# A change to a kernel

A Trainium2 kernel in raw Bass. Each change is traced through the code before it is run; then its result is given, and at the end why.

## The inputs

From the reference program:

~~~python
kernel_name = 'mk_early_fusion_d2_tok_img1024_r4_3d11f0'
~~~

The reference program's inputs, by name, type and shape:

~~~text
x: float32 [16, 3, 128, 128]
txt: float32 [16, 77, 256]
L0_tok_Wp: float32 [256, 768]
L0_tok_b: float32 [256]
L0_attn_Wq: float32 [256, 512]
L0_attn_Wkv: float32 [256, 1024]
L0_attn_Wo: float32 [512, 256]
L0_ffn_w_gate: float32 [256, 8]
L0_ffn_w_gate_up: float32 [8, 256, 2048]
L0_ffn_w_down: float32 [8, 1024, 256]
L1_attn_wq: float32 [256, 256]
L1_attn_wk: float32 [256, 256]
L1_attn_wv: float32 [256, 256]
L1_attn_wo_w: float32 [256, 256]
L1_attn_wo_b: float32 [256]
L1_ffn_attn_mask: bool [1024, 1024]
L1_ffn_Wg: float32 [256, 16]
L1_ffn_Wq: float32 [16, 256, 64]
L1_ffn_bq: float32 [16, 64]
L1_ffn_Wkv: float32 [16, 256, 128]
L1_ffn_bkv: float32 [16, 128]
L1_ffn_Wo: float32 [16, 64, 256]
L1_ffn_bo: float32 [256]
L1_ffn_ln_g: float32 [256]
L1_ffn_ln_b: float32 [256]
~~~

## The kernel

This version passes the check below. Parts that the changes do not touch are left out, as marked.

~~~python
import concourse.bass as bass
from concourse import mybir
from contextlib import ExitStack
IMAGES = 16
PATCHES = 64
TEXT = 77
SEQ = PATCHES + TEXT
D = 256
P = 128
KC = D // P
TILES = -(-IMAGES * SEQ // P)
ROWS = TILES * P
REST = SEQ - P
# ... lines 14 to 18 left out
HG = P // DH1
RQ = HG * REST
# ... lines 21 to 23 left out
EXPERTS = 8
# ... lines 25 to 30 left out
HF, DHF = 16, 64
POS = ROWS // IMAGES
GB = P // IMAGES
PAIRS = HF // 2
GROUPS = 3
GT = TILES // GROUPS
HT = GT // 2
EXPW = KC * 2 * F + FK * D
# ... lines 39 to 44 left out
class Count:
# ... lines 46 to 50 left out
    def enter(self, i, per):
        self.mark, self.per, self.off = self.n, per, i * per
    def leave(self, turns):
        assert self.n - self.mark == self.per, (self.n - self.mark, self.per)
        self.n, self.off = self.mark + self.per * turns, 0
def ds(start, size):
    return bass.ds(start, size)
# ... lines 58 to 60 left out
def fusion_kernel(nc, patches, txt, pos_table, row_vectors, w_tok, w_qkv0, w_o0, w_gate, w_gu, w_down,
                  w_qkv1, w_o1, rope, w_router, w_qkvf, b_qkvf, w_of, constants, out):
    f32, i32 = mybir.dt.float32, mybir.dt.int32
    ALU, ACT, X = mybir.AluOpType, mybir.ActivationFunctionType, mybir.AxisListType.X
    ctx = ExitStack()
    with ctx:
# ... lines 67 to 80 left out
        ao1_d = dram("attn1_scratch", [ROWS, D])
        x3_d = dram("x3_scratch", [ROWS, D])
        h3_d = dram("h3_scratch", [ROWS, D])
        aof_d = dram("aof_scratch", [POS * HF, D])
        psum = ctx.enter_context(nc.psum_tensor("psum", [P, 8, 512], f32))
        const = sb("const", [P, C_WIDTH])
        ident = const[:, C_IDENT:C_IDENT + P]
        tri = const[:, C_TRI:C_TRI + P]
        blockones = const[:, C_BLOCK:C_BLOCK + P]
# ... lines 90 to 97 left out
        rowv = sb("rowv", [P, 5, D])
        ones = sb("ones", [P, P])
        zeros = sb("zeros", [P, D])
        minus16 = sb("minus16", [P, 1])
        eps = sb("eps", [P, 1])
# ... lines 103 to 108 left out
        wexp = sb("wexp", [P, 2 * EXPW])
# ... lines 110 to 123 left out
        def S(name):
            if name not in sems:
                sems[name] = ctx.enter_context(nc.semaphore(name))
            return sems[name]
        def view(base, at, *shape):
            n = 1
            for x in shape:
                n *= x
            v = base[:, at:at + n]
            if len(shape) == 1:
                return v
            names = "abcd"[:len(shape)]
            return v.rearrange(f"p ({' '.join(names)}) -> p {' '.join(names)}", **dict(zip(names, shape)))
# ... lines 137 to 216 left out
        vraw = view(wexp, 4512, 2, 2 * HG * V1)
# ... lines 218 to 227 left out
        FIRST_AT, LAST_AT = (0, UNIT + 4 * REST), (4 * P, UNIT)
# ... lines 229 to 237 left out
        xg = view(big, TILES * D, TILES, D)
        xgs = view(wexp, 8960, GT, D)
        stg = view(work, 0, GT, 6)
        mvg = view(work, 40, GT, 2)
        rg = view(work, 56, GT)
        lg3 = view(work, 512, TILES, HF)
# ... lines 244 to 246 left out
        m3 = view(work, 1952, 3 * GB)
        sel = view(work, 1980, TILES, HF)
        selb = view(work, 2268, 2, GB, HF)
        sel_all = view(work, 2524, TILES, P)
        hgT = view(big, 2 * TILES * D, KC, HF, POS)
        x3T = view(work, 4828, 2, KC, P)
        wf = view(wexp, 0, 2, KC, 3, 2 * DHF)
        wof = view(wexp, 1536, 2, D)
        bf = view(wexp, 2048, PAIRS, 3)
# ... lines 256 to 262 stand in the diff
        rf = view(wexp, 4048, 2)
        aofm = view(wexp, 4052, 2, 2, D)
        aofr = view(wexp, 5076, 2, 2, D)
# ... lines 266 to 272 stand in the diff
            return bass.AP(rows_d.tensor, 0, [[D, POS], [SEQ * D, IMAGES], [1, D]])
        ROWS_X2, ROWS_X1, ROWS_A1, ROWS_X3 = (TILES * n for n in range(4))
        PRODUCT_O1, PRODUCT_ROUTER = (TILES * n for n in range(1, 3))
        RESIDUAL_3 = GT
        ROOT_3, ROOT_4, ROOT_5 = GROUPS, GROUPS + TILES // 2, 2 * GROUPS + TILES // 2
        YG_FROM = 32 * (TILES // RING)
        TOTALS, PROBS_T, CHOICES = 1, 2, 3
        W0_HIGH, EXP_GATES, EXP_HEADS = 1, 2, 3
        DID = {name: n + 1 for n, name in enumerate((
            "w0low_ready",
            "tables_ready",
            "gmix_ready",
            "ys_slot_ready",
            "v1_ones",
# ... lines 287 to 295 left out
        def _(sp):
            sp.dma_start(wtok_sb, w_tok).then_inc(S("tables_ld"), 16)
            sp.dma_start(posb, pos_table).then_inc(S("tables_ld"), 16)
            sp.dma_start(rowv[:, :, :], row_vectors).then_inc(S("tables_ld"), 16)
            with sp.Fori(0, IMAGES // 4) as i:
                for s in range(2):
                    t = 2 * i + s
                    sp.wait_ge(S("tok_ps"), t + 1)
                    sp.dma_start(pt[:, s, :, :], patches[ds(t, 1), :, :, :].rearrange("o p k n -> p (o k) n")).then_inc(S(f"pt_ld{s}"), 16)
# ... lines 305 to 309 left out
            sp.dma_start(wo_sb[:, :, :], w_o0).then_inc(S("weights_ld"), 16)
            sp.dma_start(wgate_sb[:, :, :], w_gate).then_inc(S("weights_ld"), 16)
            sp.dma_start(wrout_sb[:, :, :], w_router).then_inc(S("weights_ld"), 16)
            sp.dma_start(aof_d[SEQ * HF:POS * HF, :], zeros[0:(POS - SEQ) * HF, :]).then_inc(S("zero_st"), 16)
            with sp.Fori(0, TILES // 2) as i:
                for s in range(2):
                    t = 2 * i + s
                    sp.wait_ge(S("v0_ready"), t + 2)
                    sp.dma_start(v0_d[ds(t * P, P), :], vst[:, s, :]).then_inc(S(f"v0_st{s}"), 16)
# ... lines 319 to 321 left out
            sp.dma_start(wqkv1_sb, w_qkv1).then_inc(S("weights_ld"), 16)
            sp.dma_start(wo1_sb, w_o1).then_inc(S("weights_ld"), 16)
            sp.wait_ge(S("qkT_ready"), 2 * TILES + 2)
            for b in range(IMAGES):
# ... lines 326 to 329 left out
                sp.dma_start(vrest[:, s, :], v0_d[b * SEQ + P:b * SEQ + P + KR, :].unsqueeze(0).to_broadcast([CH0, KR, INNER])).then_inc(S(f"v0_ld{s}"), 16)
            sp.wait_ge(S("dve_did"), DID["tables_ready"])
            for e in range(EXPERTS):
                end = sp.value_load(pad_tab[0:1, e:e + 1], min_val=e * REGION, max_val=e * REGION + ROWS)
                sp.dma_start(xs_d[ds(end, P), :], zeros[:, :]).then_inc(S("zero_st"), 16)
            for r in range(RING):
                sp.wait_ge(S(f"xs_st{r}"), 32 * len(range(r, TILES, RING)))
            sp.wait_ge(S("zero_st"), 16 * (EXPERTS + 1))
            for j in range(SLOT_TILES):
# ... lines 339 to 341 left out
                sp.dma_start(xsl[:, s, :], xs_d[ds(row, P), :]).then_inc(S(f"xsl_ld{s}"), 16)
            with sp.Fori(0, TILES // 2) as i:
                for s in range(2):
                    t = 2 * i + s
                    sp.wait_ge(S("qkr_ready"), t + 1)
                    sp.dma_start(rp[:, s, :, :], rope[:, ds(t, 1), :, :].rearrange("p o k n -> p (o k) n")).then_inc(S(f"rp_ld{s}"), 16)
            for s in range(2):
                sp.wait_ge(S(f"v1_st{s}"), 16 * (TILES // 2 + 1))
            sp.wait_ge(S("vraw_zero"), 1)
            with sp.Fori(0, IMAGES // 2) as i:
                for s in range(2):
                    b = 2 * i + s
                    sp.wait_ge(S("pv1_ps"), b + 1)
                    sp.dma_start(v1m[:, s, :, :], v1_d[ds(b * SEQ, P), :].rearrange("p (h v) -> p h v", h=H1)).then_inc(S(f"v1_ld{s}"), 16)
                    sp.dma_start(vraw[0:RQ, s, :], v1_d[ds(b * SEQ + P, REST), :].unsqueeze(0).to_broadcast([HG, REST, H1 * V1])).then_inc(S(f"v1_ld{s}"), 16)
            for s in range(2):
                sp.wait_ge(S(f"a1_st{s}"), 16 * (IMAGES // 2 + 1))
                sp.wait_ge(S(f"a1r_st{s}"), 32 * (IMAGES // 2 + 1))
            sp.wait_ge(S("a1_pad"), 16)
            with sp.Fori(0, TILES // 2) as i:
                for s in range(2):
                    t = 2 * i + s
                    sp.wait_ge(S("rowsT_ps"), ROWS_A1 + t + 1)
                    sp.dma_start(a1T_in[:, s, :], ao1_d[ds(t * P, P), :]).then_inc(S(f"aT_ld{s}"), 16)
            with sp.Fori(0, GROUPS) as g:
                sp.wait_ge(S("x3_ready"), g + 1)
                sp.dma_start(x3_d[ds(g * GT * P, GT * P), :].rearrange("(t p) d -> p t d", p=P), x3[:, ds(g * GT, GT), :]).then_inc(S("x3_st"), 16)
            sp.wait_ge(S("x3_st"), 16 * GROUPS)
            for r in range(2):
                sp.sem_inc(S(f"xg_ld{r}"), 16 * HT)
            def load_rows(rows, rows_d, t, loaded):
                for n in range(HT):
                    sp.dma_start(rows[:, ds(t + n, 1), :].rearrange("p o d -> p (o d)"), by_position(rows_d)[ds((t + n) * GB, GB), :, :]).then_inc(loaded, 16)
            with sp.Fori(0, GROUPS) as g:
                for r in range(2):
                    sp.wait_ge(S(f"xg_ld{r}"), 16 * HT * (g + 1))
                    sp.sem_inc(S("passed"), 1)
                    load_rows(xg, x3_d, g * GT + r * HT, S(f"xg_ld{r}"))
            sp.wait_ge(S("h3_st"), 16)
            with sp.Fori(0, GROUPS) as g:
# ... lines 382 to 396 stand in the diff
            for r in range(2):
                sp.sem_inc(S(f"aofl_ld{r}"), 16)
            with sp.Fori(0, GROUPS) as g:
                for r in range(2):
# ... lines 401 to 406 stand in the diff
            nc.gpsimd.memset(ones[:, :], 1.0).then_inc(S("fills"), 1)
            nc.gpsimd.memset(minus16[:, :], -16.0).then_inc(S("fills"), 1)
            nc.gpsimd.memset(eps[:, :], 1e-5).then_inc(S("fills"), 1)
            def scatter(t):
                pool.wait_ge(S("slot_ready"), t + 1)
                for k in range(2):
                    nc.gpsimd.indirect_dma_start(xs_d, bass.IndirectOffsetOnAxis(slot[:, t, k:k + 1], 0), xn2(t), None).then_inc(S(f"xs_st{t % RING}"), 16)
            for n, (at, w_) in enumerate(((0, w_gu[0, :, 0:2048]), (2048, w_gu[0, :, 2048:4096]), (4096, w_down[0, :, :]))):
                pool.wait_ge(S("v0_ps"), 2 * n + 1)
                nc.gpsimd.dma_start(wraw0[:, at:at + 2048], w_).then_inc(S("wexp_ld"), 16)
# ... lines 417 to 424 left out
            for e in range(1, EXPERTS):
                at = ((e + 1) % 2) * EXPW
# ... lines 427 to 431 left out
                nc.gpsimd.tensor_copy(f32r(whigh[:, at:at + EXPW]), wraw).then_inc(S("split"), 1)
                pool.wait_ge(S("split"), e + 3)
                nc.gpsimd.tensor_tensor(f32r(wlow[:, at:at + EXPW]), wraw, whigh[:, at:at + EXPW], ALU.subtract).then_inc(S("wexp_ready"), 1)
# ... lines 435 to 440 left out
            for t in range(TILES):
                if t >= RING:
                    pool.wait_ge(S("combined"), t - RING + 1)
                for k in range(2):
                    nc.gpsimd.indirect_dma_start(yg[:, k, t, :], None, ys_d, bass.IndirectOffsetOnAxis(ys_slot[:, t, k:k + 1], 0)).then_inc(S(f"xs_st{t % RING}"), 16)
            pool.wait_ge(S("qkT1_ready"), 5)
            nc.gpsimd.memset(vraw, 0.0).then_inc(S("vraw_zero"), 1)
            with pool.Fori(0, IMAGES // 2) as i:
                for s in range(2):
                    b = 2 * i + s
                    pool.wait_ge(S("qkT1_ready"), b + 5)
                    pool.wait_ge(S("sr_ps"), b + 1)
                    nc.gpsimd.tensor_copy(q1[:, s, :, :], qkT1[:, 0:2, ds(b * SEQ, P)])
                    for g in range(2):
                        nc.gpsimd.tensor_tensor(kblk[:, s, g, :, :], qkT1[:, 2 + g, ds(b * SEQ, SEQ)].unsqueeze(1).to_broadcast([P, HG, SEQ]),
                                                headmask.unsqueeze(2).to_broadcast([P, HG, SEQ]), ALU.mult)
                    for g in range(2):
                        m = nc.gpsimd.tensor_tensor(qblk[:, s, g, :].rearrange("p (h i) -> p h i", h=HG),
                                                    qkT1[:, g, ds(b * SEQ + P, REST)].unsqueeze(1).to_broadcast([P, HG, REST]),
                                                    headmask.unsqueeze(2).to_broadcast([P, HG, REST]), ALU.mult)
                    m.then_inc(S("q1_ready"), 1)
                    pool.wait_ge(S(f"v1_ld{s}"), 32 * (i + 1))
                    pool.wait_ge(S("pv1_ps"), b + 1)
                    nc.gpsimd.tensor_tensor(vdiag[:, s, :, :, :], vraw[:, s, :].rearrange("p (g h v) -> p g h v", g=2, h=HG),
                                            restmask.unsqueeze(1).unsqueeze(3).to_broadcast([P, 2, HG, V1]), ALU.mult).then_inc(S("vdiag_ready"), 1)
            pool.wait_ge(S("xn1_ready"), TILES)
            nc.gpsimd.tensor_tensor(h[:, :, :], h[:, :, :], rowv[:, 1, :].unsqueeze(1).to_broadcast([P, TILES, D]), ALU.add).then_inc(S("h_bias"), 1)
            with pool.Fori(0, GROUPS) as g:
                pool.wait_ge(S("x3_ready"), g + 1)
                nc.gpsimd.tensor_tensor(h[:, ds(g * GT, GT), :], h[:, ds(g * GT, GT), :], rowv[:, 4, :].unsqueeze(1).to_broadcast([P, GT, D]), ALU.add).then_inc(S("h3_ready"), 1)
            pool.wait_ge(S("rowsT_ps"), ROWS_X3 + TILES + 2)
            with pool.Fori(0, GROUPS) as g:
                for n in range(GT):
                    t = g * GT + n
                    pool.wait_ge(S("hg_ps"), t + 1)
                    nc.gpsimd.tensor_copy(xgs[:, n, :], xg[:, t, :]).then_inc(S("xgs_ready"), 1)
            pool.wait_ge(S("hgT_ready"), 2 * TILES + 4)
            with pool.Fori(0, PAIRS // 2) as i:
                for s in range(2):
# ... lines 480 to 490 stand in the diff
            act.dma_start(h0_img[:, PATCHES:SEQ, :], txt).then_inc(S("h0_st"), 16)
            act.wait_ge(S("fills"), 4)
            act.dma_start(h0_d[IMAGES * SEQ:ROWS, :], zeros[0:ROWS - IMAGES * SEQ, :]).then_inc(S("h0_st"), 16)
            act.dma_start(const[:, :], constants).then_inc(S("w0_ld"), 16)
            act.dma_start(wqkv_sb, w_qkv0).then_inc(S("w0_ld"), 16)
            for s in range(2):
                act.sem_inc(S(f"tok_st{s}"), 32)
            with act.Fori(0, IMAGES // 4) as i:
                for s in range(2):
                    t = 2 * i + s
                    act.wait_ge(S("tok_ready"), t + 3)
                    for r in range(2):
                        act.dma_start(h0_img[ds(2 * t + r, 1), 0:PATCHES, :].rearrange("o n d -> (o n) d"),
# ... lines 504 to 511 left out
            def root0(g):
                act.wait_ge(S("ln_stats"), g + 1)
                nc.scalar.activation(rstd[:, g * GT:(g + 1) * GT], mv[:, g * GT:(g + 1) * GT, 1], ACT.Sqrt).then_inc(S("ln_root"), 1)
# ... lines 515 to 523 left out
            def qkv_step(t, s, i, first=False, last=False):
# ... lines 525 to 535 left out
                nc.scalar.activation(snorm[:, s, :], ssum[:, s, :], ACT.Sqrt).then_inc(S("snorm_ready"), 1)
# ... lines 537 to 544 left out
            with act.Fori(2, TILES // 2 - 1) as i:
                qkv_step(2 * i + 1, 1, i)
                qkv_step(2 * i + 2, 0, i + 1)
            qkv_step(TILES - 1, 1, TILES // 2 - 1, last=True)
            keep_qkT(TILES - 1)
            act.wait_ge(S("fills"), 4)
            def exp0(b):
                s = b % 2
                if b >= 2:
                    act.wait_ge(S("v0_ps"), b - 1)
                act.wait_ge(S("s0_ps"), 2 * b + 1)
                nc.scalar.activation(view(pm[:, s, Q0:Q0 + S0], 0, 2, 3 * SEQ), psum[:, 2:4, 0:3 * SEQ], ACT.Exp,
                                     bias=minus16[:, :], scale=16.0).then_inc(S("p0_ready"), 1)
                act.wait_ge(S("s0_ps"), 2 * b + 2)
                nc.scalar.activation(view(pm[:, s, 0:Q0], 0, 2, 2 * SEQ), psum[:, 0:2, 0:2 * SEQ], ACT.Exp,
                                     bias=minus16[:, :], scale=16.0).then_inc(S("p0_ready"), 1)
# ... lines 561 to 565 left out
            def first_reciprocal(b):
# ... lines 567 to 570 left out
                nc.scalar.activation(r0[:, s, :, :], r0[:, s, :, :], ACT.Exp, scale=-1.0).then_inc(S("r0_ready"), 1)
            def root2(t):
                act.wait_ge(S("var2_ready"), t + 2)
                nc.scalar.activation(rstd[:, t:t + 2], mv[:, t:t + 2, 1], ACT.Ln, bias=eps[:, :]).then_inc(S("log_ready"), 1)
                act.wait_ge(S("log_ready"), logs.next())
                nc.scalar.activation(rstd[:, t:t + 2], rstd[:, t:t + 2], ACT.Exp, scale=-0.5).then_inc(S("root2_ready"), 2)
# ... lines 577 to 604 left out
            nc.scalar.activation(gmix, gmix, ACT.Exp).then_inc(S("act_did"), 1)
# ... lines 606 to 618 left out
            def keep_y(j, s, i):
# ... lines 620 to 623 left out
                act.dma_start(ys_d[ds(j * P, P), :], yst[:, s, :]).then_inc(S(f"ys_st{s}"), 16)
# ... lines 625 to 640 left out
            def root1(p_):
                act.wait_ge(S("ln_stats"), ROOT_3 + p_ + 1)
                nc.scalar.activation(rstd[:, 2 * p_:2 * p_ + 2], mv[:, 2 * p_:2 * p_ + 2, 1], ACT.Sqrt, bias=eps[:, :]).then_inc(S("ln_root"), 1)
            def norm1(t):
                act.wait_ge(S("scale_ready"), t // 2 + 1)
                if t >= 2:
                    act.wait_ge(S("rowsT_ps"), ROWS_X1 + t + 1)
                nc.scalar.activation(xn[:, t % 2, :], h[:, t, :], ACT.Identity, bias=mv[:, t, 0:1], scale=rstd[:, t:t + 1]).then_inc(S("xn1_ready"), 1)
            def keep_qkT1(t):
                act.wait_ge(S("qkT1_ps"), t + 3)
                nc.scalar.activation(qkT1[:, :, ds(t * P, P)], psum[:, 6, :].rearrange("p (k n) -> p k n", k=4), ACT.Copy).then_inc(S("qkT1_ready"), 1)
# ... lines 652 to 677 left out
            keep_qkT1(TILES - 1)
            for s in range(2):
                act.sem_inc(S(f"a1_st{s}"), 16)
                act.sem_inc(S(f"a1r_st{s}"), 32)
            act.sem_inc(S("wT_ready"), 2)
            act.dma_start(ao1_d[IMAGES * SEQ:ROWS, :], zeros[0:ROWS - IMAGES * SEQ, :]).then_inc(S("a1_pad"), 16)
            def exp1(b, s, u):
                act.wait_ge(S("s1_read"), 4 * b + u + 3)
                w = wts[:, s, u // 2, (u % 2) * UNIT:(u % 2 + 1) * UNIT]
                nc.scalar.activation(w, w, ACT.Exp, scale=DH1 ** -0.5).then_inc(S("p1_ready"), 1)
            def keep_wT(b, s, n):
                act.wait_ge(S("wT_ps"), 5 * b + n + 1)
# ... lines 690 to 694 left out
            def exp_rest(b):
                act.wait_ge(S("mr_ready"), b + 1)
                for g in range(2):
                    m = nc.scalar.activation(wr[0:RQ, g, :], psum[0:RQ, 7, g * SEQ:(g + 1) * SEQ], ACT.Exp, bias=mr[0:RQ, g:g + 1],
                                             scale=DH1 ** -0.5, accum_out=rr[0:RQ, g:g + 1])
# ... lines 700 to 705 left out
            def store_main(b, s):
                act.wait_ge(S("a1_ready"), b + 1)
                act.dma_start(ao1_d[ds(b * SEQ, P), :], a1m[:, s, :, :].rearrange("p h v -> p (h v)")).then_inc(S(f"a1_st{s}"), 16)
            def store_rest(b, s):
                act.wait_ge(S("a1r_ready"), b + 2)
                for g in range(2):
                    act.dma_start(ao1_d[ds(b * SEQ + P, REST), g * P:(g + 1) * P].rearrange("q (h d) -> h q d", h=HG), a1r[0:RQ, s, g, :]).then_inc(S(f"a1r_st{s}"), 16)
# ... lines 713 to 741 left out
            def root4(g):
                act.wait_ge(S("ln_stats"), ROOT_4 + g + 1)
                nc.scalar.activation(rg, mvg[:, :, 1], ACT.Sqrt).then_inc(S("ln_root"), 1)
# ... lines 745 to 758 left out
            act.wait_ge(S("h3_ready"), GROUPS)
            act.dma_start(h3_d.rearrange("(t p) d -> p t d", p=P), h[:, :, :]).then_inc(S("h3_st"), 16)
            act.wait_ge(S("dve_did"), DID["lg3_ready"])
            nc.scalar.activation(lg3, lg3, ACT.Exp).then_inc(S("act_did"), 1)
            act.sem_inc(S("hgT_ready"), 4)
            with act.Fori(0, TILES // 2) as i:
                for s in range(2):
                    t = 2 * i + s
                    act.wait_ge(S("hg_ps"), t + 5)
                    for k in range(KC):
                        nc.scalar.activation(hgT[:, k, :, ds(t * GB, GB)].rearrange("p h b -> p b h"),
# ... lines 770 to 803 stand in the diff
            def step(ins):
                ins.then_inc(S("dve_step"), 1)
                dve.wait_ge(S("dve_step"), c.next())
            def root_tiles(lo, hi, n):
                for t in range(lo, hi):
                    m = nc.vector.bn_aggr(mv[:, t, :], st6[:, t, :])
                step(m)
                step(nc.vector.tensor_scalar(mv[:, lo:hi, 1], mv[:, lo:hi, 1], 1e-5, None, ALU.add))
                dve.sem_inc(S("ln_stats"), 1)
                dve.wait_ge(S("ln_root"), n)
                step(nc.vector.reciprocal(rstd[:, lo:hi], rstd[:, lo:hi]))
            def normed(out_, t):
                return nc.vector.tensor_scalar(out_, h[:, t, :], mv[:, t, 0:1], rstd[:, ds(t, 1)], ALU.subtract, ALU.mult)
            dve.wait_ge(S("tables_ld"), 48)
            step(nc.vector.tensor_tensor(posb, posb, rowv[:, 0, :], ALU.add))
# ... lines 819 to 841 left out
            def low_x0T(t, s):
                dve.wait_ge(S("xT_ready"), t + 3)
                nc.vector.tensor_tensor(f32r(x0Tl[:, s, :, :]), psum[:, 5, 0:D].rearrange("p (k n) -> p k n", k=KC), xTh[:, s, :, :],
                                        ALU.subtract).then_inc(S("xTl_ready"), 1)
            def qk_step(t, s, ahead=2):
# ... lines 847 to 852 left out
                nc.vector.tensor_reduce(ssum[:, s, :], sq.rearrange("p (g d) -> p g d", d=DH0), X, ALU.add).then_inc(S("ssum_ready"), 1)
# ... lines 854 to 857 left out
                nc.vector.tensor_tensor(qkn[:, s, :].rearrange("p (g d) -> p g d", d=DH0),
                                        psum[:, 2 * s:2 * s + 2, :].rearrange("p a (g d) -> p (a g) d", d=DH0),
                                        snorm[:, s, :].unsqueeze(2).to_broadcast([P, 16, DH0]), ALU.mult).then_inc(S("qkn_ready"), 1)
# ... lines 861 to 914 left out
            def choose(t, n=2):
                rows, shape = slice(t, t + n), [P, n, EXPERTS]
# ... lines 917 to 929 left out
            def give_slots(t, n=2):
                rows = slice(t, t + n)
# ... lines 932 to 1082 left out
            def scale1(p_):
                rows = slice(2 * p_, 2 * p_ + 2)
                dve.wait_ge(S("ln_root"), ROOT_3 + p_ + 1)
                step(nc.vector.reciprocal(rstd[:, rows], rstd[:, rows]))
                nc.vector.scalar_tensor_tensor(out=mv[:, rows, 0], in0=mv[:, rows, 0], scalar=-1.0, in1=rstd[:, rows],
                                               op0=ALU.mult, op1=ALU.mult).then_inc(S("scale_ready"), 1)
# ... lines 1089 to 1136 left out
            def divide_main(b, s, turn):
# ... lines 1138 to 1141 left out
                nc.vector.tensor_tensor(a1m[:, s, :, :], pv[:, :, 0:DH1], rs1.unsqueeze(2).to_broadcast([P, H1, DH1]), ALU.mult).then_inc(S("a1_ready"), 1)
            def divide_rest(b, s, turn):
# ... lines 1144 to 1149 left out
                nc.vector.tensor_tensor(a1r[0:RQ, s, :, :], a1r[0:RQ, s, :, :], rr[0:RQ, :].unsqueeze(2).to_broadcast([RQ, 2, DH1]), ALU.mult).then_inc(S("a1r_ready"), 1)
            def image1_dve(b, s, turn, first=False, last=False):
# ... lines 1152 to 1156 left out
                if not last:
# ... lines 1158 to 1163 left out
            with dve.Fori(0, IMAGES // 2 - 1) as i:
                c.enter(i, 18)
                image1_dve(2 * i + 1, 1, i)
                image1_dve(2 * i + 2, 0, i + 1)
                c.leave(IMAGES // 2 - 1)
            image1_dve(IMAGES - 1, 1, IMAGES // 2 - 1, last=True)
            divide_main(IMAGES - 1, 1, IMAGES // 2 - 1)
            dve.wait_ge(S("h_bias"), 1)
            def group_root(before, g):
                dve.sem_inc(S("passed"), 1)
                for n in range(GT):
                    m = nc.vector.bn_aggr(mvg[:, n, :], stg[:, n, :])
                step(m)
                step(nc.vector.tensor_scalar(mvg[:, :, 1], mvg[:, :, 1], 1e-5, None, ALU.add))
                dve.sem_inc(S("ln_stats"), 1)
                dve.wait_ge(S("ln_root"), before + g + 1)
                step(nc.vector.reciprocal(rg, rg))
            with dve.Fori(0, GROUPS) as g:
                c.enter(g, 5)
# ... lines 1183 to 1188 left out
                for n in range(GT):
                    m = nc.vector.bn_stats(stg[:, n, :], h[:, g * GT + n, :])
# ... lines 1191 to 1197 left out
            with dve.Fori(0, GROUPS) as g:
                for n in range(GT):
                    t = g * GT + n
                    if n % HT == 0:
                        dve.wait_ge(S(f"xg_ld{n // HT}"), 16 * HT * (g + 2))
                    dve.wait_ge(S("rowsT_ps"), ROWS_X3 + t - 1)
                    nc.vector.tensor_copy(xgs[:, n, :], xg[:, t, :]).then_inc(S("xgs_ready"), 1)
# ... lines 1205 to 1234 left out
            step(nc.vector.tensor_copy(sel, psum[:, 6, 0:TILES * HF].rearrange("p (t h) -> p t h", h=HF)))
            dve.sem_inc(S("sel_all_ready"), 2)
            def select_tile(t, s):
                dve.wait_ge(S("hg_ps"), t + 3)
                nc.vector.tensor_tensor(selb[:, s, :, :], sel[:, t, :].unsqueeze(1).to_broadcast([P, GB, HF]),
                                        headmask.unsqueeze(2).to_broadcast([P, GB, HF]), ALU.mult).then_inc(S("selb_ready"), 1)
            def keep_selection(t, s):
                dve.wait_ge(S("hg_ps"), t + 5)
                nc.vector.tensor_copy(sel_all[:, t, :], psum[:, 2 + s, 0:P]).then_inc(S("sel_all_ready"), 1)
            select_tile(0, 0)
            with dve.Fori(0, TILES // 2 - 1) as i:
                for s in range(2):
                    select_tile(2 * i + s + 1, 1 - s)
                    keep_selection(2 * i + s, s)
            select_tile(TILES - 1, 1)
            keep_selection(TILES - 2, 0)
            keep_selection(TILES - 1, 1)
            dve.wait_ge(S("bf_ld"), 16)
            dve.sem_inc(S("vf_ready"), 2)
            dve.sem_inc(S("af_ready"), 1)
# ... lines 1255 to 1315 stand in the diff
            pe.wait_ge(S("tables_ld"), 48)
            with pe.Fori(0, IMAGES // 4) as i:
                for s in range(2):
# ... lines 1319 to 1379 left out
            def weights_of(s, ch, r):
                at = r * 2 * SEQ + ch * SEQ if ch < 2 else Q0 + r * 3 * SEQ + (ch - 2) * SEQ
                return pm[:, s, at:at + SEQ]
            def rest_of(s, r, lo, n):
                at = Q0 + r * 3 * SEQ + 2 * SEQ
# ... lines 1385 to 1524 left out
            before, ready, at = first, expert_of(1), place_of(1)
# ... lines 1526 to 1577 left out
            def transpose1(b, s, n):
# ... lines 1579 to 1582 left out
                if n < 4:
                    for hd in range(4):
                        at = FIRST_AT[n % 2] + hd * P
# ... lines 1586 to 1663 left out
            pe.wait_ge(S("weights_ld"), 16 * 3)
# ... lines 1665 to 1688 left out
            for n, rows in enumerate((P, P, 32)):
                m = nc.tensor.transpose(psum[:, 6, n * P:n * P + rows], oT[0:rows, n * P:(n + 1) * P], ident[0:rows, 0:rows])
# ... lines 1691 to 1694 left out
            with pe.Fori(0, GROUPS) as g:
                for n in range(GT):
# ... lines 1697 to 1700 left out
                    pe.wait_ge(S("hgT_ready"), 2 * t + 2)
                    selm = selb[:, s, :, :].rearrange("p b h -> p (b h)")
# ... lines 1703 to 1710 stand in the diff
                    for r in range(2):
                        for k in range(KC):
# ... lines 1713 to 1746 stand in the diff
    c = np.zeros((P, C_WIDTH), np.float32)
    r = np.arange(P)
    c[:, C_IDENT:C_IDENT + P] = np.eye(P)
    c[:, C_TRI:C_TRI + P] = r[:, None] < r[None, :]
    c[:, C_BLOCK:C_BLOCK + P] = r[:, None] // DHF == r[None, :] // DHF
# ... lines 1752 to 1755 left out
    c[:, C_REST:C_REST + 8] = (r[:, None] // REST == np.arange(8))
# ... lines 1757 to 1771 left out
def layouts(i):
# ... lines 1773 to 1785 left out
    bf = np.stack([i["L1_ffn_bq"], i["L1_ffn_bkv"][:, :DHF], i["L1_ffn_bkv"][:, DHF:]], 1)
    bf = bf.reshape(PAIRS, 2, 3, DHF).transpose(1, 3, 0, 2).reshape(P, PAIRS * 3)
    rowv = np.stack([i["L0_tok_b"], i["L1_attn_wo_b"], i["L1_ffn_bo"], i["L1_ffn_ln_g"], i["L1_ffn_ln_b"]])
# ... lines 1789 to 1814 left out
~~~

## The check

Each version is built for the chip and then run in the instruction-level simulator with its race detector on. The run must end, and the outputs must be finite and agree with the reference within bounds. A version can fail by a data race, a semaphore race, a deadlock, NaN or inf, wrong values, a read of memory that it has not written, or a refusal by the build. The simulator fills memory that was never written with NaN and refuses most reads of bytes that still belong to an earlier tile.

## Change 1, to the kernel above

~~~diff
--- before.py
+++ after.py
@@ -256,7 +256,7 @@
         hgp = view(wexp, 2072, 2, KC, 2, SEQ)
         qf = view(wexp, 3200, SEQ)
         kf = view(wexp, 3341, SEQ)
-        vf = view(wexp, 3482, SEQ)
+        vf = view(wexp, 10500, 2, SEQ)
         ef = view(wexp, 3623, SEQ)
         af = view(wexp, 3764, 2, SEQ)
         mf = view(wexp, 4046, 2)
@@ -266,7 +266,6 @@
         o1 = view(big, 0, GT, D)
         aofl = view(big, 2 * TILES * D, TILES, D)
         h3b = view(big, 3 * TILES * D, TILES, D)
-        sel_s = view(wexp, 7636, 2, P)
         AHEAD = 2
         LASTB = SEQ - (TILES - 1) * GB
         def by_position(rows_d):
@@ -382,15 +381,17 @@
                 for r in range(2):
                     load_rows(h3b, h3_d, g * GT + r * HT, S("h3b_ld"))
             sp.dma_start(bf, b_qkvf.rearrange("p (a b) -> p a b", a=PAIRS)).then_inc(S("bf_ld"), 16)
-            def load_pair(i, s):
-                p_ = 2 * i + s
+            def load_wf(p_):
                 sp.wait_ge(S("qkvf_ps"), p_ + 1)
-                sp.dma_start(wf[:, s, :, :, :].rearrange("p k x n -> p (k x n)"), w_qkvf[ds(p_, 1), :, :].rearrange("o p n -> p (o n)")).then_inc(S(f"wf_ld{s}"), 16)
+                sp.dma_start(wf[:, p_ % 2, :, :, :].rearrange("p k x n -> p (k x n)"), w_qkvf[p_, :, :]).then_inc(S(f"wf_ld{p_ % 2}"), 16)
+            def load_wof(p_):
                 sp.wait_ge(S("aof_ps"), 2 * p_ + 2)
-                sp.dma_start(wof[:, s, :], w_of[ds(p_, 1), :, :].rearrange("o p n -> p (o n)")).then_inc(S(f"wof_ld{s}"), 16)
-            with sp.Fori(0, PAIRS // 2) as i:
-                for s in range(2):
-                    load_pair(i, s)
+                sp.dma_start(wof[:, p_ % 2, :], w_of[p_, :, :]).then_inc(S(f"wof_ld{p_ % 2}"), 16)
+            load_wf(0)
+            for p_ in range(PAIRS):
+                if p_ + 1 < PAIRS:
+                    load_wf(p_ + 1)
+                load_wof(p_)
             for s in range(2):
                 sp.wait_ge(S(f"aof_st{s}"), 32 * (PAIRS // 2 + 1))
             sp.wait_ge(S("zero_st"), 16 * (EXPERTS + 1))
@@ -401,6 +402,14 @@
                     sp.wait_ge(S(f"aofl_ld{r}"), 16 * (g + 1))
                     sp.dma_start(aofl[:, ds(g * GT + r * HT, HT), :],
                                  aof_d[ds((g * GT + r * HT) * P, HT * P), :].rearrange("(n p) d -> p n d", p=P)).then_inc(S(f"aofl_ld{r}"), 16)
+            for t in range(TILES):
+                sp.wait_ge(S("out_ready"), t + 1)
+                if t < TILES - 1:
+                    sp.dma_start(out.rearrange("s b d -> b s d")[t * GB:(t + 1) * GB, :, :], o1[:, t % GT, :]).then_inc(S(f"out_st{t % 2}"), 16)
+                else:
+                    sp.dma_start(out.rearrange("s b d -> b s d")[SEQ - LASTB:SEQ, :, :], o1[0:LASTB * IMAGES, t % GT, :]).then_inc(S(f"out_st{t % 2}"), 16)
+            for s in range(2):
+                sp.wait_ge(S(f"out_st{s}"), 16 * (TILES // 2))
         @block.gpsimd
         def _(pool):
             nc.gpsimd.memset(zeros[:, :], 0.0).then_inc(S("fills"), 1)
@@ -480,11 +489,9 @@
                     p_ = 2 * i + s
                     pool.wait_ge(S("qkvf_ps"), p_ + 1)
                     nc.gpsimd.tensor_copy(hgp[:, s, :, :, :], hgT[:, :, ds(2 * p_, 2), 0:SEQ]).then_inc(S("hgp_ready"), 1)
-            with pool.Fori(0, TILES // 2) as i:
-                for s in range(2):
-                    t = 2 * i + s
-                    pool.wait_ge(S("yf_ps"), t + 1)
-                    nc.gpsimd.tensor_copy(sel_s[:, s, :], sel_all[:, t, :]).then_inc(S("sel_ready"), 1)
+            for t in range(TILES):
+                pool.wait_ge(S("o1_ready"), t + 1)
+                nc.gpsimd.tensor_tensor(o1[:, t % GT, :], o1[:, t % GT, :], h3b[:, t, :], ALU.add).then_inc(S("out_ready"), 1)
         @block.scalar
         def _(act):
             act.wait_ge(S("pt_ld1"), 16)
@@ -770,34 +777,35 @@
                                              psum[:, s, k * P:(k + 1) * P].rearrange("p (b h) -> p b h", b=GB), ACT.Copy).then_inc(S("hgT_ready"), 1)
             for s in range(2):
                 act.sem_inc(S(f"aof_st{s}"), 32)
-            with act.Fori(0, PAIRS // 2) as i:
-                for s in range(2):
-                    p_ = 2 * i + s
-                    act.wait_ge(S("mf_ready"), p_ + 1)
-                    act.wait_ge(S("af_ready"), p_ + 1)
-                    nc.scalar.activation(ef, psum[:, 2, 0:SEQ], ACT.Exp, bias=mf[:, s:s + 1], scale=DHF ** -0.5, accum_out=rf[:, s:s + 1]).then_inc(S("ef_ready"), 1)
-                    act.wait_ge(S("aof_ready"), 2 * p_ + 4)
-                    aof_bh = aof_d.rearrange("(b h) d -> b h d", h=HF)
-                    act.dma_start(aof_bh[0:P, ds(2 * p_, 2), :], aofm[:, s, :, :]).then_inc(S(f"aof_st{s}"), 16)
-                    act.dma_start(aof_bh[P:SEQ, ds(2 * p_, 2), :], aofr[0:REST, s, :, :]).then_inc(S(f"aof_st{s}"), 16)
-            out_bs = out.rearrange("s b d -> b s d")
-            for s in range(2):
-                act.sem_inc(S(f"out_st{s}"), 16)
-            def store_group(g, last=False):
-                act.wait_ge(S("ln_stats"), ROOT_5 + g + 1)
-                nc.scalar.activation(rg, mvg[:, :, 1], ACT.Sqrt).then_inc(S("ln_root"), 1)
-                for n in range(GT):
-                    t = g * GT + n
-                    act.wait_ge(S("o1_ready"), t + 5)
-                    if last and n == GT - 1:
-                        act.dma_start(out_bs[SEQ - LASTB:SEQ, :, :], o1[0:LASTB * IMAGES, n, :]).then_inc(S(f"out_st{n % 2}"), 16)
-                    else:
-                        act.dma_start(out_bs[ds(t * GB, GB), :, :], o1[:, n, :]).then_inc(S(f"out_st{n % 2}"), 16)
-            with act.Fori(0, GROUPS - 1) as g:
-                store_group(g)
-            store_group(GROUPS - 1, last=True)
-            for s in range(2):
-                act.wait_ge(S(f"out_st{s}"), 16 * (TILES // 2 + 1))
+            aof_bh = aof_d.rearrange("(b h) d -> b h d", h=HF)
+            def store_pair(p_):
+                s = p_ % 2
+                act.wait_ge(S("aof_ready"), 2 * p_ + 4)
+                act.dma_start(aof_bh[0:P, 2 * p_:2 * p_ + 2, :], aofm[:, s, :, :]).then_inc(S(f"aof_st{s}"), 16)
+                act.dma_start(aof_bh[P:SEQ, 2 * p_:2 * p_ + 2, :], aofr[0:REST, s, :, :]).then_inc(S(f"aof_st{s}"), 16)
+            for p_ in range(PAIRS):
+                s = p_ % 2
+                act.wait_ge(S("mf_ready"), p_ + 1)
+                act.wait_ge(S("af_ready"), p_ + 1)
+                nc.scalar.activation(ef, psum[:, 2 + s, 0:SEQ], ACT.Exp, bias=mf[:, s:s + 1], scale=DHF ** -0.5, accum_out=rf[:, s:s + 1]).then_inc(S("ef_ready"), 1)
+                if p_:
+                    store_pair(p_ - 1)
+            store_pair(PAIRS - 1)
+            def root5(p_):
+                act.wait_ge(S("ln_stats"), ROOT_5 + p_ + 1)
+                at = 2 * p_ % GT
+                nc.scalar.activation(rg[:, at:at + 2], mvg[:, at:at + 2, 1], ACT.Sqrt, bias=eps[:, :]).then_inc(S("ln_root"), 1)
+            def norm5(p_):
+                act.wait_ge(S("scale_ready"), TILES // 2 + p_ + 1)
+                for t in (2 * p_, 2 * p_ + 1):
+                    if t >= GT:
+                        act.wait_ge(S(f"out_st{t % 2}"), 16 * ((t - GT) // 2 + 1))
+                    nc.scalar.activation(o1[:, t % GT, :], psum[:, t % GT, 0:D], ACT.Identity, bias=mvg[:, t % GT, 0:1], scale=rg[:, t % GT:t % GT + 1]).then_inc(S("y_read"), 1)
+            root5(0)
+            for p_ in range(1, TILES // 2):
+                root5(p_)
+                norm5(p_ - 1)
+            norm5(TILES // 2 - 1)
         @block.vector
         def _(dve):
             c = Count()
@@ -1255,61 +1263,68 @@
             dve.sem_inc(S("aof_ready"), 2)
             def bias(p_, x):
                 return bf[:, ds(p_, 1), x:x + 1].rearrange("p a b -> p (a b)")
-            def add_biases(p_, s):
+            def add_biases(p_):
+                s = p_ % 2
                 dve.wait_ge(S("qkvf_ps"), p_ + 3)
                 qkv = psum[:, s, 0:3 * SEQ].rearrange("p (x n) -> p x n", x=3)
                 step(nc.vector.tensor_scalar(qf, qkv[:, 0, :], bias(p_, 0), None, ALU.add))
                 nc.vector.scalar_tensor_tensor(out=kf, in0=qkv[:, 1, :], scalar=bias(p_, 1), in1=qf, op0=ALU.add, op1=ALU.mult).then_inc(S("kf_ready"), 1)
-                nc.vector.tensor_scalar(vf, qkv[:, 2, :], bias(p_, 2), None, ALU.add).then_inc(S("vf_ready"), 1)
-            def weigh(p_, s):
+                nc.vector.tensor_scalar(vf[:, s, :], qkv[:, 2, :], bias(p_, 2), None, ALU.add).then_inc(S("vf_ready"), 1)
+            def best_of(p_):
+                s = p_ % 2
                 dve.wait_ge(S("attf_ps"), p_ + 1)
-                step(nc.vector.tensor_reduce(mf[:, s:s + 1], psum[:, 2, 0:SEQ], X, ALU.max))
+                step(nc.vector.tensor_reduce(mf[:, s:s + 1], psum[:, 2 + s, 0:SEQ], X, ALU.max))
                 nc.vector.tensor_scalar(mf[:, s:s + 1], mf[:, s:s + 1], -(DHF ** -0.5), None, ALU.mult).then_inc(S("mf_ready"), 1)
+            def weigh(p_):
+                s = p_ % 2
                 dve.wait_ge(S("ef_ready"), p_ + 1)
                 step(nc.vector.reciprocal(rf[:, s:s + 1], rf[:, s:s + 1]))
                 dve.wait_ge(S("vf_ready"), p_ + 3)
                 dve.wait_ge(S("aof_ps"), 2 * p_ + 2)
-                nc.vector.scalar_tensor_tensor(out=af[:, s, :], in0=ef, scalar=rf[:, s:s + 1], in1=vf, op0=ALU.mult, op1=ALU.mult).then_inc(S("af_ready"), 1)
-            def add_out_bias(p_, s, i):
-                dve.wait_ge(S(f"aof_st{s}"), 32 * (i + 1))
+                nc.vector.scalar_tensor_tensor(out=af[:, s, :], in0=ef, scalar=rf[:, s:s + 1], in1=vf[:, s, :], op0=ALU.mult, op1=ALU.mult).then_inc(S("af_ready"), 1)
+            def add_out_bias(p_):
+                s = p_ % 2
+                dve.wait_ge(S(f"aof_st{s}"), 32 * (p_ // 2 + 1))
                 for n, (o_, rows, bank) in enumerate(((aofm, P, 4), (aofr, REST, 6))):
                     dve.wait_ge(S("aof_ps"), 2 * p_ + n + 5)
                     nc.vector.tensor_tensor(o_[0:rows, s, :, :], psum[0:rows, bank:bank + 2, 0:D],
                                             rowv[0:rows, 2, :].unsqueeze(1).to_broadcast([rows, 2, D]), ALU.add).then_inc(S("aof_ready"), 1)
-            def pair_dve(p_, s, i, last=False):
-                weigh(p_, s)
-                if not last:
-                    dve.wait_ge(S("af_ready"), p_ + 2)
-                    add_biases(p_ + 1, 1 - s)
-                add_out_bias(p_, s, i)
-            add_biases(0, 0)
-            with dve.Fori(0, PAIRS // 2 - 1) as i:
-                c.enter(i, 6)
-                pair_dve(2 * i, 0, i)
-                pair_dve(2 * i + 1, 1, i)
-                c.leave(PAIRS // 2 - 1)
-            pair_dve(PAIRS - 2, 0, PAIRS // 2 - 1)
-            pair_dve(PAIRS - 1, 1, PAIRS // 2 - 1, last=True)
-            dve.sem_inc(S("y_read"), GT)
-            dve.sem_inc(S("o1_ready"), 4)
+            add_biases(0)
+            for p_ in range(PAIRS):
+                best_of(p_)
+                if p_ + 1 < PAIRS:
+                    add_biases(p_ + 1)
+                if p_:
+                    add_out_bias(p_ - 1)
+                weigh(p_)
+            add_out_bias(PAIRS - 1)
+            dve.wait_ge(S("af_ready"), PAIRS + 1)
             dve.wait_ge(S("h3b_ld"), 16 * TILES)
-            with dve.Fori(0, GROUPS) as g:
-                c.enter(g, 4)
-                for n in range(GT):
-                    dve.wait_ge(S("yf_ps"), g * GT + n + 3)
-                    m = nc.vector.bn_stats(stg[:, n, :], psum[:, n, 0:D])
+            def stats5(p_):
+                for t in (2 * p_, 2 * p_ + 1):
+                    dve.wait_ge(S("yf_ps"), t + 1)
+                    m = nc.vector.bn_stats(stg[:, t % GT, :], psum[:, t % GT, 0:D])
                 step(m)
-                group_root(ROOT_5, g)
-                for s in range(2):
-                    dve.wait_ge(S(f"out_st{s}"), 16 * HT * g + 16)
-                for n in range(GT):
-                    nc.vector.scalar_tensor_tensor(out=o1[:, n, :], in0=psum[:, n, 0:D], scalar=mvg[:, n, 0:1], in1=rowv[:, 3, :],
-                                                   op0=ALU.subtract, op1=ALU.mult).then_inc(S("y_read"), 1)
-                dve.wait_ge(S("y_read"), (g + 2) * GT)
-                for n in range(GT):
-                    nc.vector.scalar_tensor_tensor(out=o1[:, n, :], in0=o1[:, n, :], scalar=rg[:, n:n + 1], in1=h3b[:, g * GT + n, :],
-                                                   op0=ALU.mult, op1=ALU.add).then_inc(S("o1_ready"), 1)
-                c.leave(GROUPS)
+                for t in (2 * p_, 2 * p_ + 1):
+                    m = nc.vector.bn_aggr(mvg[:, t % GT, :], stg[:, t % GT, :])
+                m.then_inc(S("ln_stats"), 1)
+            def scale5(p_):
+                rows = slice(2 * p_ % GT, 2 * p_ % GT + 2)
+                dve.wait_ge(S("ln_root"), ROOT_5 + p_ + 1)
+                step(nc.vector.reciprocal(rg[:, rows], rg[:, rows]))
+                nc.vector.scalar_tensor_tensor(out=mvg[:, rows, 0], in0=mvg[:, rows, 0], scalar=-1.0, in1=rg[:, rows],
+                                               op0=ALU.mult, op1=ALU.mult).then_inc(S("scale_ready"), 1)
+            def gain5(p_):
+                for t in (2 * p_, 2 * p_ + 1):
+                    dve.wait_ge(S("y_read"), t + 1)
+                    nc.vector.tensor_tensor(o1[:, t % GT, :], o1[:, t % GT, :], rowv[:, 3, :], ALU.mult).then_inc(S("o1_ready"), 1)
+            for p_ in range(TILES // 2 + 2):
+                if p_ < TILES // 2:
+                    stats5(p_)
+                if 1 <= p_ <= TILES // 2:
+                    scale5(p_ - 1)
+                if p_ >= 2:
+                    gain5(p_ - 2)
         @block.tensor
         def _(pe):
             pe.sem_inc(S("tok_ps"), 2)
@@ -1703,8 +1718,9 @@
                     for k in range(KC):
                         nc.tensor.matmul(psum[:, s, k * P:(k + 1) * P], xgs[:, n, k * P:(k + 1) * P], selm, start=True, stop=True)
                     nc.tensor.transpose(psum[:, 2 + s, 0:P], selm, ident).then_inc(S("hg_ps"), 1)
-            def qkvf_pair(p_, s, i):
-                pe.wait_ge(S(f"wf_ld{s}"), 16 * (i + 1))
+            def qkvf_pair(p_):
+                s = p_ % 2
+                pe.wait_ge(S(f"wf_ld{s}"), 16 * (p_ // 2 + 1))
                 pe.wait_ge(S("hgp_ready"), p_ + 1)
                 pe.wait_ge(S("vf_ready"), p_ + 1)
                 for x in range(3):
@@ -1713,34 +1729,32 @@
                             m = nc.tensor.matmul(psum[64 * r:64 * r + 64, s, x * SEQ:(x + 1) * SEQ], wf[:, s, k, x, 64 * r:64 * r + 64], hgp[:, s, k, r, :],
                                                  start=(k == 0), stop=(k == KC - 1))
                 m.then_inc(S("qkvf_ps"), 1)
-            def pair_pe(p_, s, i, i_next, last=False):
-                pe.wait_ge(S("kf_ready"), p_ + 1)
-                nc.tensor.matmul(psum[:, 2, 0:SEQ], blockones, kf, start=True, stop=True).then_inc(S("attf_ps"), 1)
-                if not last:
-                    qkvf_pair(p_ + 1, 1 - s, i_next)
-                pe.wait_ge(S(f"wof_ld{s}"), 16 * (i + 1))
+            def heads_out(p_):
+                s = p_ % 2
+                pe.wait_ge(S(f"wof_ld{s}"), 16 * (p_ // 2 + 1))
                 pe.wait_ge(S("af_ready"), p_ + 2)
                 pe.wait_ge(S("aof_ready"), 2 * p_ + 2)
                 for lo, n, bank in ((0, P, 4), (P, REST, 6)):
                     for r in range(2):
                         m = nc.tensor.matmul(psum[0:n, bank + r, 0:D], af[64 * r:64 * r + 64, s, lo:lo + n], wof[64 * r:64 * r + 64, s, :], start=True, stop=True)
                     m.then_inc(S("aof_ps"), 1)
-            qkvf_pair(0, 0, 0)
-            with pe.Fori(0, PAIRS // 2 - 1) as i:
-                pair_pe(2 * i, 0, i, i)
-                pair_pe(2 * i + 1, 1, i, i + 1)
-            pair_pe(PAIRS - 2, 0, PAIRS // 2 - 1, PAIRS // 2 - 1)
-            pair_pe(PAIRS - 1, 1, PAIRS // 2 - 1, 0, last=True)
-            pe.sem_inc(S("yf_ps"), 2)
-            with pe.Fori(0, GROUPS) as g:
-                for n in range(GT):
-                    t = g * GT + n
-                    pe.wait_ge(S("y_read"), t + 1)
-                    nc.tensor.matmul(psum[:, n, 0:D], ident, xg[:, t, :], start=True, stop=False)
-                    if n % HT == 0:
-                        pe.wait_ge(S(f"aofl_ld{n // HT}"), 16 * (g + 2))
-                    pe.wait_ge(S("sel_ready"), t + 1)
-                    nc.tensor.matmul(psum[:, n, 0:D], sel_s[:, n % 2, :], aofl[:, t, :], start=False, stop=True).then_inc(S("yf_ps"), 1)
+            qkvf_pair(0)
+            qkvf_pair(1)
+            for p_ in range(PAIRS):
+                pe.wait_ge(S("kf_ready"), p_ + 1)
+                nc.tensor.matmul(psum[:, 2 + p_ % 2, 0:SEQ], blockones, kf, start=True, stop=True).then_inc(S("attf_ps"), 1)
+                if p_:
+                    heads_out(p_ - 1)
+                if p_ + 2 < PAIRS:
+                    qkvf_pair(p_ + 2)
+            heads_out(PAIRS - 1)
+            for t in range(TILES):
+                if t >= GT:
+                    pe.wait_ge(S("y_read"), t - GT + 1)
+                nc.tensor.matmul(psum[:, t % GT, 0:D], ident, xg[:, t, :], start=True, stop=False)
+                if t % HT == 0:
+                    pe.wait_ge(S(f"aofl_ld{t // HT % 2}"), 16 * (t // GT + 2))
+                nc.tensor.matmul(psum[:, t % GT, 0:D], sel_all[:, t, :], aofl[:, t, :], start=False, stop=True).then_inc(S("yf_ps"), 1)
 _OUTS = [((IMAGES, SEQ, D), "float32")]
 def shape_constants():
     import numpy as np
~~~

### Trace

1. Hunks in order.
 - `vf` moves to `view(wexp, 10500, 2, SEQ)`, two slots. `sel_s` goes.
 - SP: Python loops `load_wf`/`load_wof` (`wf_ld*`, `wof_ld*`). The output stores move to SP, on `out_st{t % 2}`, gated by `out_ready`.
 - Pool: the `sel_s` copy goes; an add of `h3b` into `o1` incs `out_ready`.
 - ACT: scores alternate banks 2 and 3; `store_pair` trails by one; `root5` and `norm5` appear; the pre-increment of `out_st*` goes.
 - DVE: `best_of`/`weigh` are split; the tail becomes `stats5`, `scale5`, `gain5` per pair of tiles; the seeds of `y_read` and `o1_ready` go.
 - PE: `qkvf_pair` runs two ahead; the tail reads `sel_all` directly; the `yf_ps` seed goes.

2. Constants: 16·141 = 2256, so TILES = 18, GT = 6, HT = 3, PAIRS = 8, LASTB = 5. `xgs` ends at 8960 + 1536 = 10496, below 10500; `vf` ends at 10782. EXPW is 4096 + 2048 = 6144 by the `wraw0` pieces, so `wexp` has 12288. No printed live view overlaps; some views are left out.

3. Does `vf` get overwritten early? `add_biases(p+2)` writes slot p%2 in DVE trip p+1, after `weigh(p)` in trip p and the `step` wait of `best_of(p+1)`. `weigh(p)` waits `vf_ready >= p+3`; seed 2 plus `add_biases(p)` gives that. It holds.

4. Single `kf` and `ef`. `best_of(p)` waits `attf_ps >= p+1` before `add_biases(p+1)` rewrites `kf`. The `ef` of trip p waits `af_ready >= p+1`, seed 1, hence `weigh(p-1)`. Banks 2 and 3: the matmul of trip 2 writes bank 2 after `kf_ready >= 3`, which DVE gives after `weigh(0)`, itself after `ef_ready >= 1`. So both the reduce and the Exp have left bank 2.

5. Banks 0 and 1. `qkvf_pair(2)` waits `vf_ready >= 3`, so `add_biases(0)` has read bank 0. The first two pairs wait `hgp_ready`, and Pool had waited `hgT_ready >= 40` (seed 4 plus 36), so ACT is done with those banks. Banks 2 and 3 were last read by `keep_selection`, earlier on DVE than the `kf` increment.

6. Deadlock among the pairs, middle trip p = 3. PE needs `kf_ready >= 4` (DVE trip 2), then `heads_out(2)` needs `af_ready >= 4` (`weigh(2)`) and `aof_ready >= 6` (seed 2 plus `add_out_bias(0)`, `(1)`). `qkvf_pair(5)` needs `load_wf(5)`, which sits behind `load_wof(3)`: `aof_ps >= 8`, seed 4 (implied by the wait `2 * p_ + n + 5`) plus `heads_out(0)`, `(1)`. DVE `add_out_bias(2)` needs `aof_st0 >= 64`: seed 32 plus `store_pair(0)` from ACT trip 1. Nothing circular. Last trip: `add_out_bias(7)` waits `heads_out(7)`, which needs `af_ready >= 9`, already given by `weigh(7)`.

7. Tail, PE without a `y_read` wait for t < 6. Tile 0 writes bank 0, after `heads_out(7)` waited `af_ready >= 9`, past all readers of banks 0 to 3. Does tile 4 hit bank 4 while `add_out_bias(7)` reads it? At t = 0 PE waits `aofl_ld0 >= 32`. SP issues that load only after `aof_st* >= 160`, hence after `store_pair(7)`, hence after `aof_ready` of `add_out_bias(7)`. That wait closes it.

8. Tail counts. `y_read`: without the seed, tile 6 waits 1, which `norm5` of tile 0 gives. `ln_stats`: ROOT_5 = 15 = 3 + 9 + 3. `scale_ready`: nine from `scale1`, then p+10. `mvg` slot reuse: `stats5(3)` waits `yf_ps` of tiles 6 and 7, which need `y_read` 1 and 2, so ACT has read those biases. `rg` at p+3 is written by ACT after its wait for the `ln_stats` of `stats5(p+3)`, so behind the `y_read` counts of its own `norm5(p)`, which waited `scale_ready`. Values: y·rstd − mean·rstd, then gain, then `h3b`, which already holds the bias from `rowv[:, 4, :]`. Operands of the Pool add are SBUF only.

9. `o1` slot reuse. `norm5` for t = 6 rewrites slot 0 after `act.wait_ge(S(f"out_st{t % 2}"), 16 * ((t - GT) // 2 + 1))`, that is `out_st0 >= 16`, meant as "the store of tile 0 landed". Which increments reach `out_st0`? The stores of tiles 0, 2, 4, and so on. Does anything make the store of tile 2 start after tile 0's has completed? SP waits only `out_ready >= 3`, which comes from Pool's add of tile 2, from `gain5(1)`, from `norm5(1)`; for t < 6 none of these waits on `out_st`. So tiles 0, 2 and 4 may be in flight together on one semaphore.

10. Is queue order enough? The Trainium skill's DMA page says completion is not FIFO per issuing engine, that a DMA's sixteen increments come from engines finishing separately, and that two DMAs in flight sharing one semaphore can let an intermediate threshold pass before the earlier has landed. So `out_st0 >= 16` can be filled by part of tile 2's sixteen while tile 0's store still reads slot 0. The same holds at t = 7 on `out_st1` with tiles 1, 3 and 5.

11. Contrast within the code: the `aofl` loads wait `aofl_ld{r} >= 16 * (g + 1)` before each reissue, so one is in flight per semaphore. The removed store code put three DMAs on each `out_st`, but DVE waited for the whole group's total (64 at g = 1), which cannot be met partially. The new wait takes an intermediate value.

12. The final SP wait, `16 * (TILES // 2)` = 144, is the full total of nine stores each, so it is sound. The last `norm5` wait is 96 at t = 17, also intermediate.

13. Weighing: the pair phase and the PSUM hand-overs are ordered. The fault is the `out_st` wait that increments of different stores can meet; its consequence would be an overwrite of `o1` under a store, but the ambiguous wait is the thing a detector meets first. It stands on every schedule, since no edge orders the two stores. The forecast is a semaphore race on `out_st0` or `out_st1`. The remaining doubt is whether the detector treats stores of one queue as completing in order.

Verdict before the run: it fails with a semaphore race (chance of passing: 14 in 100).

### Result

The version failed with a semaphore race.

~~~text
SemaphoreRace: Activation (I-3845) waits for semaphore $166 out_st0 >= 16, which can be met by SP (I-1395) (incremented it to 16) and also by SP (I-1399) (incremented it to 32): on hardware the wait may pass after either.
~~~

## Trying a fix

Steps 9 and 10 found it: the wait of Activation for out_st0 >= 16 is norm5 at t = 6, and SP's increments to 16 and 32 belong to the stores of tiles 0 and 2. A repair must order store t + 2 behind store t's landing; SP, which issues both, is the place.

~~~diff
--- before.py
+++ after.py
@@ -404,4 +404,6 @@
                                  aof_d[ds((g * GT + r * HT) * P, HT * P), :].rearrange("(n p) d -> p n d", p=P)).then_inc(S(f"aofl_ld{r}"), 16)
             for t in range(TILES):
+                if t >= 2:
+                    sp.wait_ge(S(f"out_st{t % 2}"), 16 * (t // 2))
                 sp.wait_ge(S("out_ready"), t + 1)
                 if t < TILES - 1:
~~~

Before store t, SP waits for every earlier store on out_st{t % 2}: 16 * (t // 2). One store per semaphore is then in flight, so each count of norm5, 16 to 96, names one set of landed stores. Both parities are covered, and the final 144 stays. SP waits only for stores it already issued, so no cycle arises, and no semaphore or space is added. Left is a second fault in the rewritten tail or pair loops. Chance of passing: 88 in 100.

The patched version passed the check.

The run confirms that the race on `out_st0` is gone and that no second fault hid behind it in the check; the patched version was not run on a chip. The patch cures the fault on both parities but adds more order than needed. Stores of tiles 0, 2 and 4, and of 1, 3 and 5, use different slots and no longer overlap. One semaphore per slot would keep that overlap, with `norm5` and the end wait changed to match, provided that four more semaphores are free or are freed. So the try's sentence that a repair must order store t + 2 behind store t's landing was too strong.

## Why change 1 failed

The deciding rule is on the Trainium skill's DMA page: DMAs in flight that share a semaphore can fill an intermediate count before the earlier one has landed, and completion is not FIFO per issuing engine.

Before the change, DVE waited for `16 * HT * g + 16`, all that had been issued so far. The next group's stores waited for `o1_ready` increments that DVE made only after that wait, so they came behind it.

By that page a chip could be harmed: ACT may overwrite `o1` while the store reads it (not run).

The trace in hindsight. The forecast was right. Step 9 decided it, by asking what makes tile 2's store start after tile 0's completes and finding nothing. Step 10 supplied the rule.

One phrase in step 10 is too strong: "a DMA's sixteen increments come from engines finishing separately". For an SP-issued DMA the page says that only k ≤ 16 come from engines, and the sequencer writes the other 16 − k at once. That makes an early pass easier. The other counts recompute: 64, 96, 144, 160.

Step 2 rested partly on left-out views, and step 6 inferred the `aof_ps` seed from a wait. The failing result settles step 13's doubt for this wait: the detector does not take the increments of these two stores, though on one queue, as landing in order. The patched version leaves the pair phase and the PSUM hand-overs as the change wrote them, so its pass supports steps 3 to 8 within what the check covers.

To carry over. When DMAs share a semaphore and a wait for an intermediate count guards the reuse of a buffer, check that each later DMA on that semaphore is held back until that wait has passed or until the DMAs it counts have landed; otherwise add such a wait or use one semaphore per in-flight slot.
